# A change to a kernel

A Trainium2 kernel in Tile for eight cores. Each change is traced through the code before it is run; then its result is given, and at the end why.

## The inputs

From the reference program:

~~~python
kernel_name = 'mk_prb_d1_jaxref_r4_4ffff2'
~~~

The reference program's inputs, by name, type and shape, before any split over the cores:

~~~text
L0_attn_x: bfloat16 [16, 512, 256]
L0_attn_log_lambda: bfloat16 [64]
L0_attn_B_w: bfloat16 [64, 256]
L0_attn_C_w: bfloat16 [256, 64]
L0_attn_D_skip: bfloat16 [256]
L0_attn_ssm_norm_w: bfloat16 [256]
L0_attn_ffn_norm_w: bfloat16 [256]
L0_attn_w1: bfloat16 [688, 256]
L0_attn_w2: bfloat16 [256, 688]
L0_attn_w3: bfloat16 [688, 256]
L0_ffn_gate_w: bfloat16 [32, 256]
L0_ffn_gate_bias: bfloat16 [32]
L0_ffn_w_gate: bfloat16 [32, 128, 256]
L0_ffn_w_up: bfloat16 [32, 128, 256]
L0_ffn_w_down: bfloat16 [32, 256, 128]
L0_ffn_sh_gate: bfloat16 [256, 256]
L0_ffn_sh_up: bfloat16 [256, 256]
L0_ffn_sh_down: bfloat16 [256, 256]
~~~

## The kernel

This version passes the check below.

~~~python
import contextlib
import concourse.bass as bass
from concourse import mybir
from concourse.masks import make_identity
BF = mybir.dt.bfloat16
F32 = mybir.dt.float32
ALU = mybir.AluOpType
ACT = mybir.ActivationFunctionType
AX = mybir.AxisListType
P = 128
D = 256
NE = 32
FF = 688
NJ = 8
BLOCKS = [(0, 4), (4, 3), (7, 1)]
CORES = ("core_a", "core_b", "hbm")
LAG = [2, 2, 2]
GROUP = [list(range(8))]
def input_shard_spec():
    return {"L0_attn_x": (CORES, None, None)}
def kernel(tc, ins, outs):
    nc = tc.nc
    v, s, g, pe, sp = nc.vector, nc.scalar, nc.gpsimd, nc.tensor, nc.sync
    i = {k.replace("L0_", ""): a[tuple([slice(None)] * len(a.shape))] for k, a in ins.items()}
    out = outs[0][:, :, :].flatten_outer_dims()
    x = i["attn_x"].flatten_outer_dims()
    with contextlib.ExitStack() as st:
        const = st.enter_context(tc.sbuf_pool(name="const", bufs=1))
        wp = st.enter_context(tc.sbuf_pool(name="weights", bufs=1))
        act = st.enter_context(tc.sbuf_pool(name="act", bufs=1))
        tmp = st.enter_context(tc.sbuf_pool(name="tmp", bufs=3))
        work = st.enter_context(tc.sbuf_pool(name="work", bufs=4))
        apool = st.enter_context(tc.sbuf_pool(name="apool", bufs=16))
        cbp = st.enter_context(tc.sbuf_pool(name="cbp", bufs=8))
        dram = st.enter_context(tc.tile_pool(name="dram", bufs=1, space=bass.MemoryType.DRAM))
        pacc = st.enter_context(tc.psum_pool(name="pacc", bufs=1))
        pgu = st.enter_context(tc.psum_pool(name="pgu", bufs=4))
        psm = st.enter_context(tc.psum_pool(name="psm", bufs=2))
        swap = [0]
        def sm_tile(shape, dt, name):
            if swap[0]:
                swap[0] += 1
                return pacc.tile(shape, dt, name=name, tag=f"acc{swap[0] % 2}")
            return psm.tile(shape, dt, name=name, tag="sm")
        x_sb = act.tile([P, NJ, D], BF, name="x_sb")
        xv = x.rearrange("(j p) d -> p j d", p=P)
        order_pool = contextlib.ExitStack()
        order_pool.enter_context(tc.manual_schedule(engines={mybir.EngineType.Pool, mybir.EngineType.SP}))
        sp.dma_start(out=x_sb[:, 0, :], in_=xv[:, 0, :])
        s.dma_start(out=x_sb[:, 1, :], in_=xv[:, 1, :])
        g.dma_start(out=x_sb[:, 2:4, :], in_=xv[:, 2:4, :])
        shg = wp.tile([P, 2, 256], BF, name="shg")
        shu = wp.tile([P, 2, 256], BF, name="shu")
        shd = wp.tile([P, 2, 256], BF, name="shd")
        gT = wp.tile([P, 2, NE], BF, name="gT")
        xT = act.tile([P, 2, 1024], BF, name="xT")
        BwT = wp.tile([P, 2, 64], BF, name="BwT")
        gw = wp.tile([NE, D], BF, name="gw")
        g.dma_start(out=gw[:], in_=i["ffn_gate_w"])
        sp.dma_start_transpose(out=shg[:], in_=i["ffn_sh_gate"])
        sp.dma_start_transpose(out=shu[:], in_=i["ffn_sh_up"])
        ones = const.tile([P, 512], BF, name="ones")
        v.memset(ones[:], 1.0)
        ident = const.tile([P, P], BF, name="ident")
        make_identity(nc, ident[:])
        mhalf = const.tile([P, 4], F32, name="mhalf")
        v.memset(mhalf[:], -0.5)
        warm = const.tile([P, 1], F32, name="warm")
        s.activation(out=warm[:], in_=ones[:, 0:1], func=ACT.Silu)
        lam = const.tile([64, 1], BF, name="lam")
        bias = const.tile([P, NE], BF, name="bias")
        g.dma_start(out=bias[:], in_=i["ffn_gate_bias"].rearrange("(o e) -> o e", o=1).to_broadcast([P, NE]))
        ssw = const.tile([P, 2], BF, name="ssw")
        ffw = const.tile([P, 2], BF, name="ffw")
        dsk = const.tile([P, D], BF, name="dsk")
        ssb = const.tile([P, D], BF, name="ssb")
        ffb = const.tile([P, D], BF, name="ffb")
        Cw = wp.tile([P, 2, P], BF, name="Cw")
        w2r = wp.tile([P, 2, P], BF, name="w2r")
        bus = [act.tile([P, 4, P], BF, name=f"bus{h}") for h in range(2)]
        combs = [act.tile([P, 4, P], BF, name=f"comb{h}") for h in range(2)]
        a_tail = act.tile([P, 1, 512], BF, name="a_tail")
        w1T = wp.tile([P, 2, FF], BF, name="w1T")
        w3T = wp.tile([P, 2, FF], BF, name="w3T")
        w13 = wp.tile([P, 2, 112], BF, name="w13")
        w2T = wp.tile([P, 6, D], BF, name="w2T")
        wgv = i["ffn_w_gate"].rearrange("e i h -> (e i) h")
        wuv = i["ffn_w_up"].rearrange("e i h -> (e i) h")
        wdv = i["ffn_w_down"].rearrange("e h i -> (e h) i")
        GS = [4, 4, 8, 8, 8]
        wg, wu, wd, where, est = [], [], [], [], []
        for k, gs in enumerate(GS):
            wg.append(wp.tile([P, 2, gs * P], BF, name=f"wg{k}"))
            wu.append(wp.tile([P, 2, gs * P], BF, name=f"wu{k}"))
            wd.append(wp.tile([P, 1, gs * D], BF, name=f"wd{k}"))
            est.append(len(where))
            where += [(k, r) for r in range(gs)]
        def load_wd(k):
            e0, e1 = est[k], est[k] + GS[k]
            sp.dma_start_transpose(out=wd[k][:], in_=wdv[e0 * D:e1 * D, :])
        def load_w(k, down=True):
            e0, e1 = est[k], est[k] + GS[k]
            sp.dma_start_transpose(out=wg[k][:], in_=wgv[e0 * P:e1 * P, :])
            sp.dma_start_transpose(out=wu[k][:], in_=wuv[e0 * P:e1 * P, :])
            if k == 0:
                sp.dma_start_transpose(out=shd[:], in_=i["ffn_sh_down"])
            if down:
                load_wd(k)
        for k in range(3):
            load_w(k, down=(k < 2))
        sp.dma_start_transpose(out=BwT[:], in_=i["attn_B_w"])
        def late_weights():
            load_wd(2)
            load_w(3)
            sp.dma_start_transpose(out=xT[:, :, 512:1024], in_=x[512:1024, :])
            load_w(4)
        def ffn_weights():
            sp.dma_start_transpose(out=w1T[:], in_=i["attn_w1"])
            sp.dma_start_transpose(out=w3T[:], in_=i["attn_w3"])
        def ffn_down_weights():
            sp.dma_start_transpose(out=w2T[:, 0:5, :], in_=i["attn_w2"][:, 0:640])
        wps = pgu.tile([P, 512], F32, name="wps", tag="gu")
        def warm_up(n, w=512, after=None):
            with contextlib.ExitStack() as es:
                if after is not None:
                    es.enter_context(tc.issue_after(after.ins))
                for k in range(n):
                    ii = pe.matmul(wps[:, 0:w], lhsT=ones[:, 0:P], rhs=ones[:, 0:w], start=True, stop=True)
            return ii
        mv = const.tile([P, NJ, 2], F32, name="mv")
        rstd = const.tile([P, NJ], F32, name="rstd")
        ve = const.tile([P, NJ], F32, name="ve")
        xn = act.tile([P, NJ, D], BF, name="xn")
        xnT = act.tile([P, 2, 1024], BF, name="xnT")
        def ln_stats(j0, n, mid=None):
            bss = []
            for j in range(j0, j0 + n):
                bss.append(tmp.tile([P, 6], F32, name="bs"))
                v.bn_stats(out=bss[-1][:], in_=x_sb[:, j, :])
            for k, j in enumerate(range(j0, j0 + n)):
                v.bn_aggr(out=mv[:, j, :], in_=bss[k][:])
            js = slice(j0, j0 + n)
            if mid:
                mid()
            v.tensor_scalar_add(ve[:, js], mv[:, js, 1], 1e-5)
            g.tensor_tensor(out=rstd[:, js], in0=ve[:, js], in1=mhalf[:, 0:n], op=ALU.pow)
        def ln_apply(j0, n):
            for j in range(j0, j0 + n):
                v.tensor_scalar(out=xn[:, j, :], in0=x_sb[:, j, :], scalar1=mv[:, j, 0:1], scalar2=rstd[:, j:j + 1],
                                op0=ALU.subtract, op1=ALU.mult)
        def ln(j0, n):
            ln_stats(j0, n)
            ln_apply(j0, n)
        def transposed(dst, src, j0, n, scale=None, evac=None):
            pt = sm_tile([P, 2, n, P], BF, name="pt")
            for k in range(n):
                for c in range(2):
                    ii = pe.transpose(pt[:, c, k, :], src[:, j0 + k, c * P:(c + 1) * P], ident[:])
            for c in range(2):
                d = dst[:, c, j0 * P:(j0 + n) * P]
                sv = pt[:, c, :, :].rearrange("p a b -> p (a b)")
                if scale is not None:
                    s.activation(out=d, in_=sv, func=ACT.Copy, scale=scale[:, c:c + 1])
                else:
                    (evac[c] if evac else s.copy)(out=d, in_=sv)
            return ii
        wsum = const.tile([P, NE], F32, name="wsum")
        bias5 = const.tile([P, NE], F32, name="bias5")
        cd = [dram.tile([NE, 512], BF, name=f"cd{h}") for h in range(2)]
        BIG = 1e30
        sh3 = [P, 4, NE]
        def b3(a, n):
            return a.unsqueeze(2).to_broadcast([P, 4, n])
        def e3(a):
            return a.unsqueeze(1).to_broadcast(sh3)
        def route_steps(h):
            js = slice(4 * h, 4 * h + 4)
            R = {}
            def t(name, shape, dt=F32):
                R[name] = act.tile(shape, dt, name=f"{name}{h}", tag=f"r_{name}")
                return R[name]
            def sm():
                mw = t("mw", sh3)
                g.tensor_tensor(out=mw[:], in0=e3(wsum[:]), in1=b3(mv[:, js, 0], NE), op=ALU.mult)
            R["pre"] = sm
            def s0():
                lg = sm_tile(sh3, F32, name="lg")
                for k in range(4):
                    j = 4 * h + k
                    for c in range(2):
                        R["mm"] = pe.matmul(lg[:, k, :], lhsT=xT[:, c, j * P:(j + 1) * P], rhs=gT[:, c, :], start=(c == 0), stop=(c == 1))
                R["lg"] = lg
            def s1():
                lg = R["lg"]
                mw = R["mw"]
                v.tensor_tensor(out=mw[:], in0=lg[:], in1=mw[:], op=ALU.subtract)
                v.tensor_tensor(out=mw[:], in0=mw[:], in1=b3(rstd[:, js], NE), op=ALU.mult)
                th = t("th", sh3)
                s.activation(out=th[:], in_=mw[:], func=ACT.Tanh, scale=0.5)
                scores = t("scores", sh3)
                g.tensor_scalar(out=scores[:], in0=th[:], scalar1=0.5, scalar2=0.5, op0=ALU.mult, op1=ALU.add)
                sc = t("sc", sh3)
                v.scalar_tensor_tensor(out=sc[:], in0=th[:], scalar=0.5, in1=e3(bias5[:]), op0=ALU.mult, op1=ALU.add)
            def s2():
                scp = R["sc"][:].rearrange("p j (g a b) -> p (j g) a b", a=2, b=2)
                hi = t("hi", [P, 32, 2])
                pr = t("pr", [P, 32, 2])
                v.tensor_tensor(out=hi[:], in0=scp[:, :, :, 0], in1=scp[:, :, :, 1], op=ALU.max)
                v.tensor_tensor(out=pr[:], in0=scp[:, :, :, 0], in1=scp[:, :, :, 1], op=ALU.add)
                gs = t("gs", [P, 32])
                g2 = t("g2", [P, 32])
                v.tensor_tensor(out=gs[:], in0=hi[:, :, 0], in1=hi[:, :, 1], op=ALU.add)
                v.tensor_tensor(out=g2[:], in0=pr[:, :, 0], in1=pr[:, :, 1], op=ALU.max)
                v.tensor_tensor(out=gs[:], in0=gs[:], in1=g2[:], op=ALU.max)
                gm = t("gm", [P, 32])
                gtop = t("gtop", [P, 4, 8])
                with contextlib.ExitStack() as es:
                    if h == 0:
                        es.enter_context(tc.issue_after(last["dve"].ins))
                    for k in range(4):
                        v.max(out=gtop[:, k, :], in_=gs[:, k * 8:(k + 1) * 8])
                v.memset(gtop[:, :, 4:8], -BIG)
                for k in range(4):
                    v.match_replace(out=gm[:, k * 8:(k + 1) * 8], in_to_replace=gtop[:, k, :], in_values=gs[:, k * 8:(k + 1) * 8],
                                    imm_value=BIG)
            def s3():
                msk = t("msk", sh3)
                v.scalar_tensor_tensor(out=msk[:].rearrange("p j (g a) -> p (j g) a", a=4),
                                       in0=R["gm"][:].unsqueeze(2).to_broadcast([P, 32, 4]), scalar=BIG,
                                       in1=R["sc"][:].rearrange("p j (g a) -> p (j g) a", a=4), op0=ALU.is_equal, op1=ALU.mult)
                top = t("top", [P, 4, 8])
                mr = t("mr", sh3)
                for k in range(4):
                    v.max(out=top[:, k, :], in_=msk[:, k, :])
                for k in range(4):
                    v.match_replace(out=mr[:, k, :], in_to_replace=top[:, k, :], in_values=msk[:, k, :], imm_value=BIG)
            def s4():
                cw = t("cw", [P, 4, NE + 1])
                v.memset(cw[:, :, NE], 1e-20)
                v.scalar_tensor_tensor(out=cw[:, :, 0:NE], in0=R["mr"][:], scalar=BIG, in1=R["scores"][:], op0=ALU.is_equal, op1=ALU.mult)
                den = t("den", [P, 4])
                v.reduce_sum(out=den[:], in_=cw[:], axis=AX.X)
                v.reciprocal(den[:], den[:])
                comb = combs[h]
                R["comb"] = v.scalar_tensor_tensor(out=comb[:, :, 0:NE], in0=cw[:, :, 0:NE], scalar=2.5, in1=b3(den[:], NE), op0=ALU.mult, op1=ALU.mult)
            def s4b():
                comb = combs[h]
                cps = pgu.tile([P, 512], BF, name="cps", tag="gu") if h == 0 else sm_tile([P, 512], BF, name="cps")
                for k in range(4):
                    pe.transpose(cps[:, k * P:(k + 1) * P], comb[:, k, :], ident[:])
                cT = t("cT", [NE, 512], BF)
                s.copy(out=cT[:], in_=cps[0:NE, :])
                if h == 0:
                    for e4 in range(2):
                        tt = cbp.tile([P, 4, 512], BF, name="cb", tag="cb")
                        cbs[0, e4] = tt[:]
                        for k in range(4):
                            src = cT[e4 * 4 + k:e4 * 4 + k + 1, :]
                            g.dma_start(out=tt[:, k, :], in_=src.unsqueeze(1).to_broadcast([1, P, 512]))
                        if e4 == 0:
                            g.dma_start(out=cd[h][:], in_=cT[:])
                    g.memset(wd[2][:, 0, 0:2], 0.0)
                    late_weights()
                else:
                    g.dma_start(out=cd[h][:], in_=cT[:])
            return [s0, s1, s2, s3, s4, s4b, R]
        def load_cb(b, e4, eng):
            j0, nj = BLOCKS[b]
            T = nj * P
            t = cbp.tile([P, 2048], BF, name="cb", tag="cb")
            tv = t[:, 0:4 * T].rearrange("p (e t) -> p e t", e=4)
            h, jj = divmod(j0, 4)
            src = cd[h][e4 * 4:(e4 + 1) * 4, jj * P:jj * P + T]
            ins_ = eng.dma_start(out=tv, in_=src.unsqueeze(0).to_broadcast([P, 4, T]))
            return tv, ins_
        CwT = wp.tile([P, D], BF, name="CwT")
        dsw = const.tile([P, D], BF, name="dsw")
        lamf = const.tile([P, 1], F32, name="lamf")
        ffwf = const.tile([P, 2], F32, name="ffwf")
        v2 = const.tile([P, NJ], F32, name="v2")
        r2 = const.tile([P, NJ], F32, name="r2")
        ms = const.tile([P, NJ], F32, name="ms")
        r3 = const.tile([P, NJ], F32, name="r3")
        x2 = act.tile([P, NJ, D], F32, name="x2")
        xd = act.tile([P, 4, D], F32, name="xd")
        z = act.tile([P, NJ, D], BF, name="z")
        zT = act.tile([P, 2, 1024], BF, name="zT")
        hsT = {}
        def dsw_step():
            g.memset(lamf[64:P], 0.0)
            for h in range(2):
                g.memset(bus[h][:, :, 64:P], 0.0)
            g.tensor_tensor(out=dsw[:], in0=dsk[:], in1=ssb[:], op=ALU.mult)
        def ssm_setup():
            s.activation(out=lamf[0:64], in_=lam[:], func=ACT.Tanh, scale=0.5)
            v.tensor_scalar(out=lamf[0:64], in0=lamf[0:64], scalar1=0.5, scalar2=0.5, op0=ALU.mult, op1=ALU.add)
            for c in range(2):
                v.tensor_scalar_mul(BwT[:, c, :], BwT[:, c, :], ssw[:, c:c + 1])
            v.tensor_copy(ffwf[:], ffw[:])
            ctp = sm_tile([P, D], BF, name="ctp")
            for c in range(2):
                pe.transpose(ctp[:, c * P:(c + 1) * P], Cw[:, c, :], ident[:])
            s.copy(out=CwT[:], in_=ctp[:])
        def w2_tail():
            g.memset(w13[:, :, 48:64], 0.0)
            g.memset(w2T[:, 5, :], 0.0)
            g.memset(a_tail[:], 0.0)
            g.memset(combs[1][:, :, NE:P], 0.0)
            w2p = sm_tile([P, D], BF, name="w2p")
            for c in range(2):
                pe.transpose(w2p[:, c * P:(c + 1) * P], w2r[:, c, :], ident[:])
            s.copy(out=w2T[64:112, 5, :], in_=w2p[0:48, :])
        def w13_step():
            s.copy(out=w13[:, :, 0:48], in_=w1T[:, :, 640:FF])
            s.copy(out=w13[:, :, 64:112], in_=w3T[:, :, 640:FF])
        def r2_step(h):
            js = slice(4 * h, 4 * h + 4)
            g.tensor_tensor(out=v2[:, js], in0=rstd[:, js], in1=rstd[:, js], op=ALU.mult)
            g.tensor_tensor(out=v2[:, js], in0=v2[:, js], in1=mv[:, js, 1], op=ALU.mult)
            g.tensor_scalar(out=v2[:, js], in0=v2[:, js], scalar1=1e-6, scalar2=None, op0=ALU.add)
            g.tensor_tensor(out=r2[:, js], in0=v2[:, js], in1=mhalf[:], op=ALU.pow)
        def xd_step(h, ks=range(4)):
            for k in ks:
                j = 4 * h + k
                g.tensor_tensor(out=xd[:, j % 4, :], in0=xn[:, j, :], in1=dsw[:], op=ALU.mult)
                g.tensor_scalar(out=xd[:, j % 4, :], in0=xd[:, j % 4, :], scalar1=r2[:, j:j + 1], scalar2=None, op0=ALU.mult)
                g.tensor_tensor(out=xd[:, j % 4, :], in0=xd[:, j % 4, :], in1=xn[:, j, :], op=ALU.add)
        def scan_step(h):
            js = slice(4 * h, 4 * h + 4)
            bu = sm_tile([P, 4, 64], F32, name="bu")
            for k in range(4):
                j = 4 * h + k
                for c in range(2):
                    pe.matmul(bu[:, k, :], lhsT=xnT[:, c, j * P:(j + 1) * P], rhs=BwT[:, c, :], start=(c == 0), stop=(c == 1))
            v.tensor_tensor(out=bus[h][:, :, 0:64], in0=bu[:], in1=r2[:, js].unsqueeze(2).to_broadcast([P, 4, 64]), op=ALU.mult)
            bt = sm_tile([P, 512], BF, name="bt")
            for k in range(4):
                pe.transpose(bt[:, k * P:(k + 1) * P], bus[h][:, k, :], ident[:])
            hsT[h] = act.tile([P, 512], BF, name=f"hsT{h}")
            bts[h] = bt
            scan_piece(h, 0)
        bts = {}
        def scan_piece(h, k):
            sl = slice(k * P, (k + 1) * P)
            init = 0.0 if k == 0 else hsT[h][:, k * P - 1:k * P]
            v.tensor_tensor_scan(out=hsT[h][:, sl], data0=lamf[:].to_broadcast([P, P]), data1=bts[h][:, sl], initial=init,
                                 op0=ALU.mult, op1=ALU.add)
        def x2_step(j):
            h, k = divmod(j, 4)
            yp = sm_tile([P, D], F32, name="yp")
            pe.matmul(yp[:], lhsT=hsT[h][:, k * P:(k + 1) * P], rhs=CwT[:], start=True, stop=True)
            v.tensor_tensor(out=x2[:, j, :], in0=xd[:, j % 4, :], in1=yp[:], op=ALU.add)
            sq = tmp.tile([P, D], F32, name="sq")
            s.activation(out=sq[:], in_=x2[:, j, :], func=ACT.Square, accum_out=ms[:, j:j + 1])
        def r3_step(h):
            js = slice(4 * h, 4 * h + 4)
            g.tensor_scalar(out=ms[:, js], in0=ms[:, js], scalar1=1.0 / D, scalar2=1e-6, op0=ALU.mult, op1=ALU.add)
            g.tensor_tensor(out=r3[:, js], in0=ms[:, js], in1=mhalf[:], op=ALU.pow)
        def z_step(h, ks):
            for k in ks:
                j = 4 * h + k
                s.activation(out=z[:, j, :], in_=x2[:, j, :], func=ACT.Copy, scale=r3[:, j:j + 1])
        def dma_transposed(dst, src, j0, n):
            for j in range(j0, j0 + n):
                sp.dma_start_transpose(out=dst[:, :, j * P:(j + 1) * P], in_=src[:, j, :])
        def zf_step(ks):
            for j in ks:
                z_step(j // 4, [j % 4])
                g.tensor_tensor(out=z[:, j, :], in0=z[:, j, :], in1=ffb[:], op=ALU.mult)
                dma_transposed(zT, z, j, 1)
        def ready_step():
            jk = const.tile([1, 24], BF, name="jk")
            for k, src in enumerate((zT, xnT)):
                n = 8 if src is zT else 4
                sv = src[0:1, :, 1024 - n * P:1024].rearrange("p c (j t) -> p c j t", t=P)[:, :, :, 0]
                ii = g.tensor_copy(jk[:, 16 * k:16 * k + 2 * n].rearrange("p (c j) -> p c j", c=2), sv)
            last_pool.append(ii)
        def base_step(h):
            for k in range(4):
                j = 4 * h + k
                g.tensor_tensor(out=x2[:, j, :], in0=x2[:, j, :], in1=x_sb[:, j, :], op=ALU.add)
        units = []
        for k in range(2):
            units.append(dict(wg=lambda c, k=k: shg[:, c, k * P:(k + 1) * P], wu=lambda c, k=k: shu[:, c, k * P:(k + 1) * P],
                              wd=shd[:, k, :], src=xnT, c=None))
        for e in range(NE):
            q, r = where[e]
            units.append(dict(wg=lambda c, q=q, r=r: wg[q][:, c, r * P:(r + 1) * P], wu=lambda c, q=q, r=r: wu[q][:, c, r * P:(r + 1) * P],
                              wd=wd[q][:, 0, r * D:(r + 1) * D], src=xnT, c=e))
        for f in range(5):
            units.append(dict(wg=lambda c, f=f: w1T[:, c, f * P:(f + 1) * P], wu=lambda c, f=f: w3T[:, c, f * P:(f + 1) * P],
                              wd=w2T[:, f, :], src=zT, c=None))
        tail = dict(wg=lambda c: w13[:, c, :], wd=w2T[:, 5, :], src=zT, c=None)
        ones_ = [[u] for u in units[0:39]] + [[tail]]
        batches = {0: ones_, 1: ones_,
                   2: [units[2 + 4 * k:6 + 4 * k] for k in range(8)] + [units[0:2] + units[34:36], units[36:39], [tail]]}
        r0 = route_steps(0)
        r1 = route_steps(1)
        cbs = {}
        last_pool = []
        def cb_load(b, es, eng):
            for e4 in es:
                cbs[b, e4], ii = load_cb(b, e4, eng)
                last_pool.append(ii)
        bg = {
            (0, 1): [r0[2]],
            (0, 2): [r0[3]],
            (0, 3): [r0[4]],
            (0, 4, "post"): [r0[5], lambda: cb_load(0, range(2, 4), g)],
            (0, 5): [dsw_step, lambda: r2_step(0), lambda: xd_step(0, [0]), lambda: cb_load(0, range(4, 6), g)],
            (0, 7): [lambda: ln_stats(4, 2)],
            (0, 9): [lambda: ln_stats(6, 2), lambda: xd_step(0, [1])],
            (0, 10): [ssm_setup, lambda: cb_load(0, range(6, 8), g)],
            (0, 11): [lambda: ln_apply(4, 2)],
            (0, 12): [lambda: ln_apply(6, 2), lambda: xd_step(0, [2, 3])],
            (0, 14): [lambda: scan_step(0), r1[6]["pre"]],
            (0, 15): [lambda: scan_piece(0, 1)],
            (0, 16): [lambda: scan_piece(0, 2), lambda: dma_transposed(xnT, xn, 4, 4), ffn_weights],
            (0, 17): [lambda: scan_piece(0, 3), lambda: x2_step(0)],
            (0, 18): [lambda: x2_step(1)],
            (0, 19): [lambda: x2_step(2)],
            (0, 20): [lambda: x2_step(3)],
            (0, 21): [lambda: r2_step(1), lambda: xd_step(1, [0])],
            (0, 22): [lambda: r3_step(0), w2_tail],
            (0, 23): [r1[0], r1[1], lambda: xd_step(1, [1])],
            (0, 24): [lambda: zf_step([0]), r1[2]],
            (0, 25): [lambda: zf_step([1]), r1[3], lambda: xd_step(1, [2])],
            (0, 26): [lambda: zf_step([2])],
            (0, 27): [lambda: zf_step([3]), ffn_down_weights, lambda: xd_step(1, [3]), r1[4], r1[5]],
            (0, 28): [lambda: base_step(0)],
            (0, 29): [lambda: scan_step(1)],
            (0, 30): [lambda: scan_piece(1, 1)],
            (0, 31): [lambda: scan_piece(1, 2)],
            (0, 32): [lambda: scan_piece(1, 3), lambda: x2_step(4)],
            (0, 33): [lambda: x2_step(5), w13_step, lambda: cb_load(1, range(0, 6), g)],
            (0, 34): [lambda: x2_step(6)],
            (0, 35): [lambda: x2_step(7)],
            (0, 36): [lambda: r3_step(1)],
            (0, 37): [lambda: zf_step([4]), lambda: zf_step([5])],
            (0, 38): [lambda: zf_step([6]), lambda: zf_step([7]), lambda: cb_load(1, range(6, 8), g)],
            (0, 39): [ready_step],
            (1, 20): [lambda: cb_load(2, range(0, 8), g), lambda: base_step(1)],
        }
        def flip(dst, src, j0, n=1, eng=s.copy):
            if src is x_sb:
                pt = pgu.tile([P, 2, n, P], BF, name="ptx", tag="gu")
            else:
                pt = pacc.tile([P, 2, n, P], BF, name="ptn", tag=f"acc{j0 % 2}")
            for k in range(n):
                for c in range(2):
                    pe.transpose(pt[:, c, k, :], src[:, j0 + k, c * P:(c + 1) * P], ident[:])
            eng(out=dst[:, :, j0 * P:(j0 + n) * P], in_=pt[:].rearrange("p c n t -> p c (n t)"))
        def gtp_step():
            gtp = sm_tile([P, 2, NE], BF, name="gtp")
            for c in range(2):
                pe.transpose(gtp[:, c, :], gw[:, c * P:(c + 1) * P], ident[0:NE, 0:NE])
            s.copy(out=gT[:], in_=gtp[:])
        def ws_step():
            ws = sm_tile([P, NE], F32, name="ws")
            for c in range(2):
                pe.matmul(ws[:], lhsT=ones[:, 0:P], rhs=gT[:, c, :], start=(c == 0), stop=(c == 1))
            s.copy(out=wsum[:], in_=ws[:])
        pre0 = []
        def first(js, ks, ubs=(0, 1)):
            for j in js:
                for k in ks:
                    for ub in ubs:
                        for c in range(2):
                            pe.matmul(pre0[ub][k][:, 0, j * P:(j + 1) * P], lhsT=units[ub][("wg", "wu")[k]](c), rhs=xnT[:, c, j * P:(j + 1) * P],
                                      start=(c == 0), stop=(c == 1))
        with tc.manual_schedule(engines={mybir.EngineType.DVE, mybir.EngineType.PE, mybir.EngineType.Activation}):
            warm_up(3)
            warm_up(1, 256)
            flip(xT, x_sb, 0)
            warm_up(1, 256)
            flip(xT, x_sb, 1)
            ln_stats(0, 2)
            warm_up(1, 256)
            flip(xT, x_sb, 2, 2)
            ln_stats(2, 2, lambda: ln_apply(0, 1))
            ln_apply(1, 1)
            gtp_step()
            warm_up(1, 512)
            warm_up(1, 128)
            ws_step()
            warm_up(1, 256)
            pre0 += [[pgu.tile([P, 1, 512], F32, name=n, tag="gu") for n in ("gp", "up")] for ub in range(2)]
            flip(xnT, xn, 0)
            flip(xnT, xn, 1)
            r0[0]()
            ln_apply(2, 2)
            first([0], [0])
            flip(xnT, xn, 2)
            first([0], [1])
            flip(xnT, xn, 3)
            first([1, 2], [0, 1])
            first([3], [0, 1], [0])
            first([3], [0, 1], [1])
        r0[6]["pre"]()
        g.tensor_scalar(out=bias5[:], in0=bias[:], scalar1=0.5, scalar2=None, op0=ALU.add)
        g.dma_start(out=x_sb[:, 4:8, :], in_=xv[:, 4:8, :])
        r0[1]()
        g.dma_start(out=lam[:], in_=i["attn_log_lambda"].rearrange("(n o) -> n o", o=1))
        g.dma_start(out=ssw[:], in_=i["attn_ssm_norm_w"].rearrange("(c p) -> p c", p=P))
        g.dma_start(out=dsk[:], in_=i["attn_D_skip"].rearrange("(o e) -> o e", o=1).to_broadcast([P, D]))
        g.dma_start(out=ssb[:], in_=i["attn_ssm_norm_w"].rearrange("(o e) -> o e", o=1).to_broadcast([P, D]))
        g.memset(Cw[:, :, 64:P], 0.0)
        g.dma_start(out=Cw[:, :, 0:64], in_=i["attn_C_w"].rearrange("(c p) n -> p c n", p=P))
        g.dma_start(out=ffw[:], in_=i["attn_ffn_norm_w"].rearrange("(c p) -> p c", p=P))
        g.dma_start(out=ffb[:], in_=i["attn_ffn_norm_w"].rearrange("(o e) -> o e", o=1).to_broadcast([P, D]))
        g.memset(w2r[:, :, 48:P], 0.0)
        g.dma_start(out=w2r[:, :, 0:48], in_=i["attn_w2"].rearrange("(c p) f -> p c f", p=P)[:, :, 640:688])
        g.memset(combs[0][:, :, NE:P], 0.0)
        last = {}
        every = [act.tile([P, 8, n, D], BF, name=f"every{b}") for b, (j0, n) in enumerate(BLOCKS)]
        mine = [act.tile([P, n, D], BF, name=f"mine{b}") for b, (j0, n) in enumerate(BLOCKS)]
        pending = []
        def drain(n):
            while len(pending) > n:
                f, args = pending.pop(0)
                f(*args)
        def block(b):
            j0, nj = BLOCKS[b]
            T = nj * P
            t0 = j0 * P
            G = 512 // T
            if b == 2:
                acc = [pacc.tile([P, 2, D], F32, name=f"acc2_{k}", tag=f"acc{k}") for k in range(2)]
            elif b == 1:
                acc = [psm.tile([P, 2, D], F32, name=f"acc1_{k}", tag="sm") for k in range(2)]
                swap[0] = 1
            else:
                acc = [pacc.tile([P, 2, D], F32, name=f"acc{b}_{k}", tag=f"acc{k}") for k in range(2)]
            us = batches[b]
            nb = len(us)
            state = dict(first=True)
            def down(ub, grp, a):
                n = len(grp)
                if grp[0]["c"] is not None:
                    e = grp[0]["c"]
                    v.tensor_tensor(out=a[:, 0:n, :], in0=a[:, 0:n, :], in1=cbs[b, e // 4][:, e % 4:e % 4 + n, :], op=ALU.mult)
                for k, u in enumerate(grp):
                    lastu = ub == nb - 1 and k == len(grp) - 1
                    for jj in range(nj):
                        pe.matmul(acc[jj // 2][:, jj % 2, :], lhsT=a[:, k, jj * P:(jj + 1) * P], rhs=u["wd"],
                                  start=(state["first"] and jj % 2 == 0), stop=lastu, skip_group_check=True)
                    state["first"] = False
                if ub == nb - 1:
                    for jj in range(nj):
                        v.tensor_tensor(out=mine[b][:, jj, :], in0=acc[jj // 2][:, jj % 2, :], in1=x2[:, j0 + jj, :], op=ALU.add)
                    cc.remote_dma_broadcast_einops(every[b][:], mine[b][:], remote_sem=cc.sems[b], repeat="R p j f -> S p R j f")
            ready = []
            def finish(ub, grp, a):
                if grp[0]["c"] is not None:
                    e = grp[0]["c"]
                    v.tensor_tensor(out=a[:, 0:len(grp), :], in0=a[:, 0:len(grp), :], in1=cbs[b, e // 4][:, e % 4:e % 4 + len(grp), :], op=ALU.mult)
                ready.extend((u, a, k) for k, u in enumerate(grp))
                if ub < nb - 1:
                    return
                npair = len(ready) // 2
                assert 2 * npair == len(ready)
                for h in range(2):
                    own, oth = slice(64 * h, 64 * h + 64), slice(64 - 64 * h, 128 - 64 * h)
                    lists = [ready[0::2], ready[1::2]]
                    acc_o = psm.tile([P, D], F32, name=f"acc_o{h}", tag="sm")
                    if h == 1:
                        lists[0] = lists[0] + lists[1][-1:]
                        lists[1] = lists[1][:-1]
                    for q in range(len(lists[0])):
                        for sl, dst, ls in ((own, acc[h][:, 0, :], lists[0]), (oth, acc_o, lists[1])):
                            if q < len(ls):
                                u, a, k = ls[q]
                                pe.matmul(dst[sl, :], lhsT=a[:, k, 64 * h:64 * h + 64], rhs=u["wd"],
                                          start=q == 0, stop=q == len(ls) - 1, skip_group_check=True)
                    part = act.tile([P, D], F32, name=f"part{h}", tag="part")
                    v.tensor_tensor(out=part[own, :], in0=acc_o[oth, :], in1=x2[own, j0, :], op=ALU.add)
                    last["fin"] = v.tensor_tensor(out=mine[b][own, 0, :], in0=acc[h][own, 0, :], in1=part[own, :], op=ALU.add)
                    cc.remote_dma_broadcast_einops(every[b][own, :, 0, :], mine[b][own, 0, :], remote_sem=cc.sems[b + h], repeat="R p f -> S p R f")
            def gate_up(u, dst, k, key, lo, hi, n):
                for c in range(2):
                    pe.matmul(dst[0:n, k, lo:hi], lhsT=u[key](c), rhs=u["src"][:, c, t0 + lo:t0 + hi], start=(c == 0), stop=(c == 1))
            pre = {}
            if b == 0:
                pre.update(enumerate(pre0))
            for ub, grp in enumerate(us):
                n = len(grp)
                with contextlib.ExitStack() as es:
                    if b or ub > 3:
                        for ii in last.values():
                            es.enter_context(tc.issue_after(ii.ins))
                    for f in bg.get((b, ub), []):
                        f()
                if ub in pre:
                    gp, up = pre[ub]
                else:
                    gp = psm.tile([P, G, T], F32, name="gp", tag="sm") if b == 0 and ub in (2, 5) else pgu.tile([P, G, T], F32, name="gp", tag="gu")
                    if grp[0] is tail:
                        up = gp
                        gate_up(tail, gp, 0, "wg", 0, T, 112)
                    else:
                        up = psm.tile([P, G, T], F32, name="up", tag="sm") if b == 0 and ub in (2, 5) else pgu.tile([P, G, T], F32, name="up", tag="gu")
                        for dst, key in ((gp, "wg"), (up, "wu")):
                            for k, u in enumerate(grp):
                                gate_up(u, dst, k, key, 0, T, P)
                sg = work.tile([P, G, T], BF, name="sg", tag="sg")
                if grp[0] is tail:
                    a = a_tail[:, :, 0:T]
                    last["act"] = s.activation(out=sg[64:112, 0, :], in_=gp[0:48, 0, :], func=ACT.Silu)
                    last["dve"] = v.tensor_tensor(out=a[64:112, 0, :], in0=sg[64:112, 0, :], in1=gp[64:112, 0, :], op=ALU.mult)
                else:
                    a = apool.tile([P, G, T], BF, name="a", tag="a")
                    last["act"] = s.activation(out=sg[:, 0:n, :], in_=gp[:, 0:n, :], func=ACT.Silu)
                    with contextlib.ExitStack() as es:
                        if b == 0 and 3 <= ub < 8:
                            es.enter_context(tc.issue_after(r0[6]["comb"].ins))
                        last["dve"] = v.tensor_tensor(out=a[:, 0:n, :], in0=sg[:, 0:n, :], in1=up[:, 0:n, :], op=ALU.mult)
                pending.append((finish if b == 2 else down, (ub, grp, a)))
                for f in bg.get((b, ub, "post"), []):
                    f()
                drain(LAG[b])
        ov = out.rearrange("(r j p) d -> p r j d", r=8, p=P)
        def store_last(cc, b):
            j0, nj = BLOCKS[b]
            for h in range(2):
                own = slice(64 * h, 64 * h + 64)
                cc.wait_inc(cc.sems[b + h], 16, acquire=[every[b][own, :, 0, :]])
                ii = sp.dma_start(out=ov[own, :, j0, :], in_=every[b][own, :, 0, :])
                if h == 0:
                    tc.add_manual_dep(ii.ins, last["fin"].ins.name, mybir.DependencyInfo(mybir.DependencyClass.Sync, mybir.DependencyReason.DATA),
                                      reason="store behind the last broadcast")
        def store(cc, b, engs):
            j0, nj = BLOCKS[b]
            cc.wait_inc(cc.sems[b], 16, acquire=[every[b][:]])
            n = 8 // len(engs)
            for k, eng in enumerate(engs):
                for r in range(k * n, (k + 1) * n):
                    eng.dma_start(out=ov[:, r, j0:j0 + nj, :], in_=every[b][:, r, :, :])
        block(0)
        order_pool.close()
        tc.hold_ready_signals(GROUP, last_pool[-1].ins)
        with tc.collective(replica_groups=GROUP, shared_outs=[t[:] for t in every], sems=len(BLOCKS) + 1) as cc:
            block(1)
            block(2)
            drain(0)
            store(cc, 0, [sp])
            store(cc, 1, [sp])
            store_last(cc, 2)
~~~

## The check

Each version is built for the chip and then run in the instruction-level simulator with its race detector on. The run must end, and the outputs must be finite and agree with the reference within bounds. A version can fail by a data race, a semaphore race, a deadlock, NaN or inf, wrong values, a read of memory that it has not written, or a refusal by the build. The simulator fills memory that was never written with NaN and refuses most reads of bytes that still belong to an earlier tile. Tile gives a tile its slot at its first write; tiles of one tag take their slots in the order in which the code first writes them, while other ready work may be reordered; a deadlock over slots is found when the kernel is built. The race detector takes semaphore waits and drains, with what follows from them, as order. Queue order serves between TensorE's matmuls and transposes, except in the row-tile case below; on another engine it does not order a compute instruction's write after an earlier compute instruction's read, whatever the distance. It also counts as data races, when nothing orders them, two engines on one PSUM bank and 32-partition quadrant, reads included; two matmuls from different row tiles of one tiling mode into one bank and quadrant; and two Pool instructions in which different Q7 cores both read or both write the same 16 partitions, the cores being counted from each operand's start partition. A wait on an engine's compute instruction covers its earlier compute instructions. Most reads of SBUF or PSUM bytes last written under another tensor's name are refused, padding included.

## Change 1, to the kernel above

~~~diff
--- before.py
+++ after.py
@@ -34,7 +34,7 @@
         cbp = st.enter_context(tc.sbuf_pool(name="cbp", bufs=8))
         dram = st.enter_context(tc.tile_pool(name="dram", bufs=1, space=bass.MemoryType.DRAM))
         pacc = st.enter_context(tc.psum_pool(name="pacc", bufs=1))
-        pgu = st.enter_context(tc.psum_pool(name="pgu", bufs=4))
+        pgu = st.enter_context(tc.psum_pool(name="pgu", bufs=1))
         psm = st.enter_context(tc.psum_pool(name="psm", bufs=2))
         swap = [0]
         def sm_tile(shape, dt, name):
@@ -119,7 +119,7 @@
             sp.dma_start_transpose(out=w3T[:], in_=i["attn_w3"])
         def ffn_down_weights():
             sp.dma_start_transpose(out=w2T[:, 0:5, :], in_=i["attn_w2"][:, 0:640])
-        wps = pgu.tile([P, 512], F32, name="wps", tag="gu")
+        wps = pgu.tile([P, 512], F32, name="wps", tag="g0")
         def warm_up(n, w=512, after=None):
             with contextlib.ExitStack() as es:
                 if after is not None:
@@ -245,7 +245,7 @@
                 R["comb"] = v.scalar_tensor_tensor(out=comb[:, :, 0:NE], in0=cw[:, :, 0:NE], scalar=2.5, in1=b3(den[:], NE), op0=ALU.mult, op1=ALU.mult)
             def s4b():
                 comb = combs[h]
-                cps = pgu.tile([P, 512], BF, name="cps", tag="gu") if h == 0 else sm_tile([P, 512], BF, name="cps")
+                cps = sm_tile([P, 512], BF, name="cps")
                 for k in range(4):
                     pe.transpose(cps[:, k * P:(k + 1) * P], comb[:, k, :], ident[:])
                 cT = t("cT", [NE, 512], BF)
@@ -406,8 +406,8 @@
             (0, 1): [r0[2]],
             (0, 2): [r0[3]],
             (0, 3): [r0[4]],
-            (0, 4, "post"): [r0[5], lambda: cb_load(0, range(2, 4), g)],
-            (0, 5): [dsw_step, lambda: r2_step(0), lambda: xd_step(0, [0]), lambda: cb_load(0, range(4, 6), g)],
+            (0, 5, "post"): [r0[5], lambda: cb_load(0, range(2, 4), g)],
+            (0, 6): [dsw_step, lambda: r2_step(0), lambda: xd_step(0, [0]), lambda: cb_load(0, range(4, 6), g)],
             (0, 7): [lambda: ln_stats(4, 2)],
             (0, 9): [lambda: ln_stats(6, 2), lambda: xd_step(0, [1])],
             (0, 10): [ssm_setup, lambda: cb_load(0, range(6, 8), g)],
@@ -443,7 +443,7 @@
         }
         def flip(dst, src, j0, n=1, eng=s.copy):
             if src is x_sb:
-                pt = pgu.tile([P, 2, n, P], BF, name="ptx", tag="gu")
+                pt = pgu.tile([P, 2, n, P], BF, name="ptx", tag=f"g{j0 + 1}")
             else:
                 pt = pacc.tile([P, 2, n, P], BF, name="ptn", tag=f"acc{j0 % 2}")
             for k in range(n):
@@ -484,7 +484,7 @@
             warm_up(1, 128)
             ws_step()
             warm_up(1, 256)
-            pre0 += [[pgu.tile([P, 1, 512], F32, name=n, tag="gu") for n in ("gp", "up")] for ub in range(2)]
+            pre0 += [[pgu.tile([P, 1, 512], F32, name=n, tag=f"g{2 * ub + k}") for k, n in enumerate(("gp", "up"))] for ub in range(2)]
             flip(xnT, xn, 0)
             flip(xnT, xn, 1)
             r0[0]()
@@ -519,6 +519,12 @@
             while len(pending) > n:
                 f, args = pending.pop(0)
                 f(*args)
+        def gu_tile(b, ub, k, shape):
+            name = ("gp", "up")[k]
+            if b == 0 and ub in (2, 5):
+                return psm.tile(shape, F32, name=name, tag="sm")
+            n = (0, 1, 2, 3)[2 * (ub - 3) + k] if b == 0 and ub in (3, 4) else ub % 2 + 2 * k
+            return pgu.tile(shape, F32, name=name, tag=f"g{n}")
         def block(b):
             j0, nj = BLOCKS[b]
             T = nj * P
@@ -593,12 +599,12 @@
                 if ub in pre:
                     gp, up = pre[ub]
                 else:
-                    gp = psm.tile([P, G, T], F32, name="gp", tag="sm") if b == 0 and ub in (2, 5) else pgu.tile([P, G, T], F32, name="gp", tag="gu")
+                    gp = gu_tile(b, ub, 0, [P, G, T])
                     if grp[0] is tail:
                         up = gp
                         gate_up(tail, gp, 0, "wg", 0, T, 112)
                     else:
-                        up = psm.tile([P, G, T], F32, name="up", tag="sm") if b == 0 and ub in (2, 5) else pgu.tile([P, G, T], F32, name="up", tag="gu")
+                        up = gu_tile(b, ub, 1, [P, G, T])
                         for dst, key in ((gp, "wg"), (up, "wu")):
                             for k, u in enumerate(grp):
                                 gate_up(u, dst, k, key, 0, T, P)
@@ -617,7 +623,7 @@
                 pending.append((finish if b == 2 else down, (ub, grp, a)))
                 for f in bg.get((b, ub, "post"), []):
                     f()
-                drain(LAG[b])
+                drain(LAG[b] + (b == 0 and ub == 4))
         ov = out.rearrange("(r j p) d -> p r j d", r=8, p=P)
         def store_last(cc, b):
             j0, nj = BLOCKS[b]
~~~

### Trace

1. The diff, hunk by hunk.
 - `pgu` goes from `bufs=4` to `bufs=1`.
 - `wps` moves from tag "gu" to "g0".
 - `cps` for h == 0 moves from `pgu` to `sm_tile`, that is `psm` tag "sm".
 - `r0[5]` and `cb_load(0, range(2, 4), g)` move from (0, 4, "post") to (0, 5, "post"); the list with `dsw_step` moves from (0, 5) to (0, 6).
 - `ptx` gets tag `g{j0 + 1}`.
 - The `pre0` tiles get tags g0 to g3.
 - A new `gu_tile` chooses `psm` for ub 2 and 5 of block 0, else `pgu` with a computed tag.
 - Block 0, ub 4 drains to 3 instead of 2.

2. PSUM space. The tags in `pgu` are g0, g1, g2 and g3, one slot each. The largest tiles are [P, 512] F32 and [P, 4, 128] F32, both 2048 bytes per partition, one bank. `ptx` for n = 2 is 2·2·128·2 = 1024 bytes, padded to a bank. So `pgu` has 4 banks, `pacc` (acc0, acc1) 2, `psm` 2: 8 of 8, which is what the Trainium skill's PSUM page gives per partition. Does any use still name "gu"? `wps`, `cps`, `ptx`, `pre0` and the two allocations in `block` were the uses, and all are changed, so no fifth tag appears. It fits exactly.

3. The opening section. `wps` is g0; `flip(xT, x_sb, 0)` takes g1, `flip(xT, x_sb, 1)` g2, `flip(xT, x_sb, 2, 2)` g3. The comprehension `tag=f"g{2 * ub + k}"` gives ub 0: g0, g1; ub 1: g2, g3. Is an earlier owner still in use when these are first written? The last `warm_up(1, 256)` stands before the `pre0` line, and no later call of `warm_up` is printed. Each `ptx` is drained by the copy inside its own `flip`, ahead of `first([0], [0])`. With PE, DVE and Activation in code order here, g0 is written first by `pre0[0][0]`, g2 by `pre0[1][0]`, then g1 and g3. Each waits only on things issued earlier, so no cycle arises.

4. The tags of `gu_tile`, by hand. Block 0: ub 0 and 1 use `pre0`. ub 2: `psm`. ub 3: index 2·0 + k, g0 and g1. ub 4: index 2·1 + k, g2 and g3. ub 5: `psm`. ub 6: 0 + 2k, g0 and g2. ub 7: g1 and g3. ub 20: g0, g2. ub 38: g0, g2. ub 39, the tail, takes only k = 0: g1. Block 1 starts with g0, g2 and ends at ub 39 with g1. Block 2, ub 10: g0. In `pgu`, gate and up of one unit never share a tag, so both can be live together.

5. Can a single-slot tag stall for ever? ub 6 gate needs g0 from ub 3's gate, released once its Silu has read it; ub 6 up needs g2 from ub 4's gate, also Silu. ub 7 needs g1 and g3, the up tiles of ub 3 and 4, released by their DVE multiplies. Those multiplies are issued after `R["comb"]`, made by `r0[4]` at ub 3. Does comb need a tile of ub 6 or 7? Its chain goes from `lg` through s1 to s4; s2 also waits on `last["dve"]` of ub 0. Nothing there touches g tags after ub 0. At the tail, `gp` on g1 waits for ub 37, whose readers are ordinary. The chain always points backward.

6. The `psm` ring, order of first writes: gtp, ws, lg, ub 2 gp, ub 2 up, ub 5 gp, ub 5 up, then cps (it used to be absent), later ctp. cps takes the slot of ub 5 gp or up. Does releasing ub 5 need cps? Its Silu needs the gate matmuls with `wg[0]` (units e = 0..3 are in group 0, loaded early by `load_w(0)`), its multiply needs comb and a slot of `apool`; the tiles in use then are ub 0 to 5, six of 16. The multiply by `cbs` is in `down`, on `a`, not on PSUM. `sg` has 4 slots: ub 5's reuses ub 1's, whose multiply has no wait on comb. So ub 5 frees both slots without cps, and cps follows. Had cps stood before the ub 5 tiles the order would also be acyclic; either way no loop.

7. Does `down` find its `cbs`? Pending after ub 2: [0, 1, 2], drained to 2, down(0). After ub 3: down(1). After ub 4: [2, 3, 4] and a limit of 2 + 1 = 3, nothing pops. This is necessary, since unit ub 2 has c = 0 and `cbs[0, 0]` does not exist yet. At ub 5 the post list runs first: `r0[5]` fills `cbs[0, 0]` and `cbs[0, 1]`, `cb_load` fills e4 = 2, 3. Then drain(2) on [2, 3, 4, 5] pops 2 and 3, with e = 0 and 1, both in e4 = 0. ub 6 pops 4. e = 16 is first needed at ub 20; its e4 = 4 is loaded at ub 6. e4 = 6, 7 come at ub 10. No missing key.

8. The accumulators. `state["first"]` becomes False in down(0); ub 2 and 3 popping together only adds matmuls with start False. Order remains 0, 1, 2, …, 39, and the last carries stop. The values are the same.

9. Pool and SP are held in code order. Before: post of ub 4, then the `dsw_step` list of ub 5. Now: post of ub 5, then the same list at ub 6. No Pool or SP instruction stands between these places except those, so both streams are unchanged. In particular `g.memset(wd[2]...)` still precedes `load_wd(2)`, and the lamf memset from partition 64 keeps its neighbours. Key (0, 6) was unused, so no entry of the dictionary is overwritten.

10. Moved reads. `dsw`, `bus` padding and `lamf[64:P]` are read first by `xd_step(0, [0])` in the same list and by `scan_step(0)` at ub 14, `ssm_setup` writes `lamf[0:64]` at ub 10. `xd_step` needs r2 columns 0 to 3, written just before by `r2_step(0)`. All writers stand ahead in the code, so Tile's dependencies have the right direction.

11. cps content. Four transposes write all 512 BF columns under the name cps on 128 partitions, in BF as the input; `comb[:, :, NE:P]` is cleared by `g.memset(combs[0]...)` before `block(0)`. `s.copy` reads `cps[0:NE, :]`, all freshly written. `swap[0]` is still 0 in block 0, so `sm_tile` chooses `psm`. The tail reads rows 0:48 and 64:112, written by its 112-row matmul under its own name.

12. PSUM bank conflicts. Each tile owns a whole bank, and a new owner in a slot waits for the release of the old one, which depends on all its accessors; the engines of the old and the new tile on one bank and quadrant are thereby kept apart, as the Trainium skill's PSUM page demands.

13. Weighing. The riskiest new access is cps in the two-slot "sm" ring just behind ub 5, together with the postponed `down` of ub 2. It is closed by the drain limit of 3 at ub 4 and by ub 5 needing only comb to free its slots. No fault was found; the forecast is that the version passes, with a small remainder for the build's scheduling.

Verdict before the run: it passes the check (chance of passing: 93 in 100).

### Result

The version passed the check.

## Why change 1 passed

A near version produced NaN or inf:

~~~text
concourse.bass_interp.WorkerFailure: Worker process crashed during simulation: 1 (exit code 1), 2 (exit code 1), 3 (exit code 1), 4 (exit code 1), 5 (exit code 1), 6 (exit code 1), 7 (exit code 1), 8 (exit code 1)
Worker 1 raised bass_rust.NonfiniteError: cd0_205 has 262144 nan elements, 100%
(The other workers' errors are in this exception's `raised`, and on stderr.)
~~~

From that version to this one:

~~~diff
--- before.py
+++ after.py
@@ -408,5 +408,5 @@
             (0, 3): [r0[4]],
             (0, 5, "post"): [r0[5], lambda: cb_load(0, range(2, 4), g)],
-            (0, 5): [dsw_step, lambda: r2_step(0), lambda: xd_step(0, [0]), lambda: cb_load(0, range(4, 6), g)],
+            (0, 6): [dsw_step, lambda: r2_step(0), lambda: xd_step(0, [0]), lambda: cb_load(0, range(4, 6), g)],
             (0, 7): [lambda: ln_stats(4, 2)],
             (0, 9): [lambda: ln_stats(6, 2), lambda: xd_step(0, [1])],
~~~

The change moves `r0[5]` to `(0, 5, "post")`, and `r0[5]` is `s4b`, the only writer of `cd[0]`: `g.dma_start(out=cd[h][:], in_=cT[:])`. Every later `cb_load(0, ...)` reads that DRAM tile through `load_cb`, whose source is `cd[h][e4 * 4:(e4 + 1) * 4, ...]`. The list containing `cb_load(0, range(4, 6), g)` had stood at `(0, 5)`, and entries under `(b, ub)` run before the unit's matmuls, the `"post"` entries after them. Moving that list to `(0, 6)` keeps the write ahead of the read, as in the passing kernel, where the post of ub 4 preceded ub 5.

The near version left the list at `(0, 5)`. Its two loads were then written in the code before `s4b`, so no earlier write existed for them to depend on, and they read a tile never written, which the simulator fills with NaN. The message fits: `cd0_205` has 262144 NaN elements, and one broadcast read covers 128 × 4 × 512 = 262144. The deciding rule comes from the code's order and the check's statement on unwritten memory.

On a chip. No chip run of this version is shown, and a pass in the simulator leaves that open.

The trace in hindsight. The forecast was right. Step 9 decided it: "Now: post of ub 5, then the same list at ub 6" is the order that keeps `cd[0]` written first. The trace never named `cd[0]`, however: step 7 asked only whether the `cbs` keys exist, step 10 checked `dsw`, `bus`, `lamf` and `r2`, and step 13 called `cps` the riskiest access, so the read that broke in the near version was closed only through the unchanged Pool order. The result settles the doubts about slots and the postponed `down` for the build and simulator; that `cps` before the ub 5 tiles would also be free of a cycle is not run.

To carry over. When a step that writes a DRAM tile is moved later in a schedule of callbacks, list every callback that loads from that tile and check that each still runs after the write, counting whether entries run before or after the unit's own work.
